# A change to a kernel

A Trainium2 kernel in raw Bass. Each change is traced through the code before it is run; then its result is given, and at the end why.

## The inputs

From the reference program:

~~~python
kernel_name = 'mk_decoder_preln_d1_seqx_r8_d9ac2f'
~~~

The reference program's inputs, by name, type and shape:

~~~text
x: float32 [1, 1024, 128]
ctx_768: float32 [1, 6404, 96]
L0_attn_Wqvk: float32 [128, 384]
L0_attn_Wo: float32 [128, 128]
L0_xattn_Wq: float32 [128, 128]
L0_xattn_bq: float32 [128]
L0_xattn_Wk: float32 [96, 128]
L0_xattn_bk: float32 [128]
L0_xattn_Wv: float32 [96, 128]
L0_xattn_bv: float32 [128]
L0_xattn_Wo: float32 [128, 128]
L0_xattn_bo: float32 [128]
L0_ffn_router_w: float32 [128, 8]
L0_ffn_router_b: float32 [8]
L0_ffn_W1: float32 [8, 128, 512]
L0_ffn_b1: float32 [8, 512]
L0_ffn_W2: float32 [8, 512, 128]
L0_ffn_b2: float32 [8, 128]
~~~

## The kernel

This version passes the check below. Parts that the changes do not touch are left out, as marked.

~~~python
from contextlib import ExitStack
import concourse.bass as bass
from concourse import mybir
F32 = mybir.dt.float32
F32R = mybir.dt.float32r
BF16 = mybir.dt.bfloat16
I32 = mybir.dt.int32
U32 = mybir.dt.uint32
ACT = mybir.ActivationFunctionType
ALU = mybir.AluOpType
AX = mybir.AxisListType
SEQ, D = 1024, 128
H = 16
HD = D // H
KV, C = 6404, 96
P = 128
NBLK = SEQ // P
HALF = 512
NHALF = SEQ // HALF
KT = KV // P
TAIL = KV - KT * P
QUADS, LANES = 4, 4
ROWS = 32
COPIES = 4
PARTS = 2
Q_SIGNS = (-1.0, 1.0, -1.0, 1.0)
K_SIGNS = (-1.0, -1.0, 1.0, 1.0)
# ... lines 28 to 33 stand in the diff
MASKED = -1e30
# ... lines 35 to 38 left out
SIDE_BANK = 6
OUT_BANK = 7
SLOTS = 15
FFN_RING = 4
HID_BANKS = 3
CHAIN_BANK = 3
LAG = 2
CHUNK = 4
KRING = 3
CT_RING = 4
NCHUNK = -(-KV // (CHUNK * P))
PIECES = ((0, 13), (13, 26), (26, 38), (38, 50))
PIECE = 13 * P
PIECE_RING = 5
K_SELF = PIECE_RING * PIECE - QUADS * SEQ
K_SELF_PIECE = K_SELF // PIECE
LOADS = NHALF * QUADS * len(PIECES)
# ... lines 56 to 99 left out
PLANS = (self_plan(), cross_plan())
SELF_GROUPS, NEXT_SLOT = score_groups(((len(PLANS[0][0]), (3, 3)),), 0)
BESIDE = 198
# ... lines 103 to 109 stand in the diff
def n_groups(ph):
    return len(GROUPS[ph])
def place(ph, at):
    first, _, psum, slot = GROUPS[ph][GROUP_OF[ph][at]]
# ... lines 114 to 130 left out
    first, w, _, _ = GROUPS[0][group]
    blocks = sorted((col, place(0, at)[1]) for at in range(first, first + w)
                    for _, t, half, q0, n, col in PLANS[0][0][at][1] if half * HALF + q0 == t * P)
# ... lines 134 to 150 left out
PROJ_AT, ROWS_AT, PLAIN_AT = 13, 19, 22
TAIL_AT = (10, 37)
NORMS_AT, COLUMNS_AT = 42, 45
# ... lines 154 to 163 stand in the diff
    last = max(i for i, (_, ((g, t, half, *_),)) in enumerate(PLANS[1][0]) if load_of(half, g, t) == load)
    return GROUP_OF[1][last] + 1
def decoder_layer(nc, x, ctx, wqvk, wo_s, wq, bq, wk, bk, wv, bv, wo_x, bo, rw, rb, w1, b1, w2, b2, out):
    stack = ExitStack()
    with stack:
        def sb(name, shape, dt=F32):
            return stack.enter_context(nc.sbuf_tensor(name, shape, dt))
        def sem(name):
            return stack.enter_context(nc.semaphore(name))
        x_sb = sb("x_sb", [P, NBLK, D])
        xn = sb("xn", [P, NBLK, D])
        xnT = sb("xnT", [P, SEQ])
        attnT = sb("attnT", [P, SEQ])
        heads = sb("heads", [P, SEQ // 32, QUADS, HD])
        ctx_region = sb("ctx_region", [P, KT * C])
        ctx_sb = ctx_region[:, :].rearrange("p (t c) -> p t c", c=C)
        w2_sb = ctx_region[:, 0:E * NF * D].rearrange("p (e f d) -> p e f d", e=E, f=NF)
        ctail = sb("ctail", [TAIL, C])
        w1_region = sb("w1_region", [P, E * FF])
        ctxT = w1_region[0:C + 1, 0:CT_RING * CHUNK * P].rearrange("p (r c) -> p r c", r=CT_RING)
        w1_sb = w1_region[:, :].rearrange("p (e f) -> p e f", e=E)
        ctailT = sb("ctailT", [C + 1, H, TAIL])
        kparts_bc = sb("kparts_bc", [P, 2, PARTS, CHUNK * P])
# ... lines 187 to 189 left out
        v_self = sb("v_self", [P, H, NBLK, VC])
        v_gen = sb("v_gen", [P, KT + 1, VC])
        k_ring = sb("k_ring", [P, PIECE_RING * PIECE], F32R)
        k_self = k_ring[:, K_SELF:].rearrange("p (g c) -> p g c", g=QUADS)
        q_all = sb("q_all", [P, QUADS, SEQ], F32R)
        q_gen = sb("q_gen", [ROWS, P], F32R)
        k_gen = (k_ring[0:ROWS, K_SELF:K_SELF + SEQ], k_ring[0:ROWS, 0:KV])
# ... lines 197 to 202 stand in the diff
        wqvk_sb = sb("wqvk_sb", [D, 3 * D])
        wos_sb = sb("wos_sb", [D, D])
        wq_sb = sb("wq_sb", [D, D])
        w_quads = sb("w_quads", [D, 3, QUADS, LANES, COPIES, HD])
        wk_sb = sb("wk_sb", [C + 1, D])
        wv_sb = sb("wv_sb", [C + 1, D])
        wox_sb = sb("wox_sb", [D, D])
        bq_sb = sb("bq_sb", [D, 1])
        bq_quads = sb("bq_quads", [P, QUADS])
# ... lines 212 to 215 left out
        b1_sb = sb("b1_sb", [P, E * NF])
        b2_sb = sb("b2_sb", [E, D])
        b2T_sb = sb("b2T_sb", [D, E])
        ident = sb("ident", [P, P])
        causal = sb("causal", [P, P])
# ... lines 221 to 223 left out
        row_no = sb("row_no", [P, 1], I32)
# ... lines 225 to 231 stand in the diff
        rstd = sb("rstd", [P, NBLK])
        newton = sb("newton", [P, NBLK])
        rden = sb("rden", [P, NHALF, HALF // 32])
# ... lines 235 to 238 left out
            [:, after_squares:after_squares + PARTS * CHUNK * P].rearrange("p (i c) -> p i c", i=PARTS)
# ... lines 240 to 246 stand in the diff
        uneven = sb("uneven", [P, NCHUNK])
# ... lines 248 to 256 left out
        top_at = sb("top_at", [P, NBLK, 8], U32)
        top_f = sb("top_f", [P, NBLK, 2])
        gates = sb("gates", [P, NBLK, 2])
        gap = sb("gap", [P, NBLK])
        gap_exp = sb("gap_exp", [P, NBLK])
        expert_no = sb("expert_no", [P, NBLK, E])
# ... lines 263 to 268 stand in the diff
        psum = stack.enter_context(nc.psum_tensor("psum", [P, 8, HALF], F32))
        def bank(b):
            return psum[:, b, :]
        ks_dram = nc.dram_tensor("ks_parts", (H * ROWS, SEQ), F32).ap()
# ... lines 273 to 290 stand in the diff
            s[name] = sem(name)
        L = []
        for phase in ("self", "cross"):
# ... lines 294 to 302 stand in the diff
        tiles_of = (NBLK, KT)
        def verdict_of(eng, ph):
            eng.wait_ge(s["bounded_made"], ph + 1)
# ... lines 306 to 311 stand in the diff
        @block.sync
        def _(sp):
# ... lines 314 to 370 left out
                sp.sem_inc(G[ph]["stored"], 16)
# ... lines 372 to 395 left out
                sp.wait_ge(L[0]["qk_done"], n_groups(0))
            def load_general_self():
# ... lines 398 to 400 left out
                sp.wait_ge(G[0]["parts"], 32)
# ... lines 402 to 405 left out
            sp.wait_ge(s["tail_done"], 1)
# ... lines 407 to 412 stand in the diff
                    load_piece(load)
            early = [load for load in range(PIECE_RING, LOADS) if piece_scored(load - PIECE_RING) <= PART_AT]
            load_pieces(early)
            def load_general_cross():
                sp.wait_ge(L[1]["qk_done"], PART_AT + 2)
# ... lines 418 to 420 left out
                store_parts(1, qc_dram, q_all[:, :, :])
# ... lines 422 to 439 stand in the diff
                sp.dma_start(out_v[:, 4 * hf:4 * hf + 4, :], result[:, 4 * hf:4 * hf + 4, :]).then_inc(s["out_stored"], 16)
            sp.wait_ge(s["out_stored"], 16 * NHALF)
        @block.gpsimd
        def _(pool):
            made = {}
            def after(ins, what="pool_step"):
                made[what] = made.get(what, 0) + 1
                ins.then_inc(s[what], 1)
                pool.wait_ge(s[what], made[what])
# ... lines 449 to 458 left out
            after(pool.affine_select(out=causal[:, :], in_=causal[:, :], compare_op=ALU.is_ge, fill=0.0, base=0,
                               pattern=[[1, P]], channel_multiplier=-1), "consts_made")
            for t, width, n in ((head_rows, HD, H), (tail_rows, TAIL, H), (lane_rows, ROWS, LANES)):
                after(pool.memset(t[:, :], 1.0))
                after(pool.affine_select(out=t[:, :], in_=t[:, :], compare_op=ALU.is_ge, fill=0.0, base=0,
                                         pattern=[[-width, n]], channel_multiplier=1))
                after(pool.affine_select(out=t[:, :], in_=t[:, :], compare_op=ALU.is_ge, fill=0.0, base=width - 1,
# ... lines 466 to 471 stand in the diff
            n_v = (NBLK, KT + 1)
            def nothing_to_load():
                pool.nop()
            def load_v_general(ph):
                if ph == 0:
                    pool.memset(mask_wide, 0.0).then_inc(G[0]["tail"], 1)
                    pool.wait_ge(G[0]["tail"], 1)
                    pool.affine_select(out=mask_wide, in_=mask_wide, compare_op=ALU.is_ge, fill=MASKED, base=SEQ - P,
                                       pattern=[[-1, 2 * SEQ - P]], channel_multiplier=1).then_inc(G[0]["mask"], 1)
                    pool.wait_ge(G[0]["mask"], 1)
                with pool.Fori(0, H) as h:
                    pool.wait_ge(G[ph]["round"], h * NBLK + 1)
                    pool.tensor_copy(v_gen[:, 0:n_v[ph], :],
                                     v_all[ph][:, bass.ds(h, 1), :, :].rearrange("p a t c -> p (a t) c"))\
                        .then_inc(G[ph]["v"], 1)
                pool.wait_ge(G[ph]["round"], H * NBLK + 1)
# ... lines 488 to 497 stand in the diff
                act.activation(dst, src, ACT.Copy).then_inc(done, n)
            def norm_transposed(hf, sem, n):
                act.wait_ge(s["normT_ps"], n)
                evac(xnT[:, hf * HALF:(hf + 1) * HALF], bank(hf), s[sem])
# ... lines 502 to 573 left out
            def general_exponentials(ph):
                nc_, keys = chunks_of[ph], keys_of[ph]
                with act.Fori(0, H) as h:
                    with act.Fori(0, NBLK) as b:
# ... lines 578 to 583 left out
                        for c in range(nc_):
# ... lines 585 to 592 left out
                            ins.then_inc(G[ph]["turned"], 1)
# ... lines 594 to 597 left out
            def general_cross():
                general_exponentials(1)
# ... lines 600 to 607 stand in the diff
                act.activation(hidden[:, n % FFN_RING, :], bank(n % HID_BANKS), ACT.Relu,
                               bias=b1_sb[:, e * NF + f:e * NF + f + 1]).then_inc(s["hid_relu"], 1)
# ... lines 610 to 612 left out
        def _(dve):
            made = {}
            def step(ins, what="dve_step"):
                made[what] = made.get(what, 0) + 1
                ins.then_inc(s[what], 1)
                dve.wait_ge(s[what], made[what])
# ... lines 619 to 641 left out
            dve.wait_ge(s["rows_made"], 1)
# ... lines 643 to 649 stand in the diff
                stats_of(hf)
            normalise_rows(0, NHALF)
# ... lines 652 to 718 left out
            def rows_turned(hf, base=2, src=SIDE_BANK):
                dve.wait_ge(s["normT_ps"], base + hf + 1)
                dve.tensor_copy(xnT[:, hf * HALF:(hf + 1) * HALF], bank(src)).then_inc(s["normT_done"], 1)
# ... lines 722 to 725 left out
            def query_parts(m):
# ... lines 727 to 729 left out
                step(dve.tensor_scalar(x_low, bank(SIDE_BANK), bq_quads[:, g:g + 1], low[:, 0:1], ALU.add, ALU.mult),
                     "qquad_step")
# ... lines 732 to 738 stand in the diff
                def unit(n):
                    g, hf, batches, _ = ends[n]
                    dve.wait_ge(L[ph]["pv_batches"], batches)
                    dve.transpose(turned[:, hf, :], bank(sum_bank(ph, hf, g))).then_inc(L[ph][f"turned{hf}"], 1)
                    kept[hf] += 1
                    dve.wait_ge(L[ph][f"turned{hf}"], kept[hf])
# ... lines 745 to 755 left out
                if ph == 0:
                    for group in range(n_groups(0)):
                        if group in MASKED_GROUPS:
                            dve.wait_ge(L[0]["exp_done"], group + 1)
                            for at, n_at, col in diagonals(group):
                                here = probs[:, at:at + n_at, col:col + P]
                                ins = dve.tensor_tensor(here, here, causal[:, :].unsqueeze(1).to_broadcast([P, n_at, P]),
                                                        ALU.mult)
                            ins.then_inc(L[0]["masked"], 1)
                        while n < len(ends) and ends[n][3] + 1 <= group:
                            unit(n)
                            n += 1
# ... lines 768 to 773 stand in the diff
                    n += 1
            def general_rows(ph):
# ... lines 776 to 790 left out
                with dve.Fori(0, H) as h:
                    with dve.Fori(0, NBLK) as b:
# ... lines 793 to 796 left out
                        for c in range(nc_):
# ... lines 798 to 800 left out
                            if ph == 0:
                                at = b * -P + ((NBLK - 1) * P + c * HALF)
                                ins = dve.scalar_tensor_tensor(raw(c, w), src, scale, mask_wide[:, bass.ds(at, w)],
# ... lines 804 to 830 left out
                        dve.tensor_scalar(neg_max[:, :], neg_max[:, :], -1.0, None, ALU.mult).then_inc(G[ph]["maxed"], 1)
# ... lines 832 to 851 left out
                    dve.sem_inc(G[ph]["mask"], 1)
# ... lines 853 to 899 left out
            def router_rows(hf, src):
                dve.wait_ge(s["router_ps"], hf + 1)
                step(dve.tensor_scalar(logitsT[:, hf * HALF:(hf + 1) * HALF], bank(src)[0:E, :], rb_sb[:, 0:1], None,
                                       ALU.add), "logitsT_done")
            def two_experts(hf, src):
                here = slice(4 * hf, 4 * hf + 4)
                dve.wait_ge(s["logits_ps"], hf + 1)
                step(dve.tensor_copy(logits[:, here, :], bank(src)[:, 0:4 * E].rearrange("p (b e) -> p b e", e=E)))
                for b in range(4 * hf, 4 * hf + 4):
                    ins = dve.max(top[:, b, :], logits[:, b, :])
                step(ins)
# ... lines 911 to 917 stand in the diff
                dve.wait_ge(s["gap_exp_done"], hf + 1)
                step(dve.tensor_scalar(gates[:, here, 1], gap_exp[:, here], 1.0, None, ALU.add))
# ... lines 920 to 928 stand in the diff
                dve.wait_ge(s["combineT_ps"], hf + 1)
                step(dve.tensor_copy(gatesT[:, hf, :], bank(src)[0:E, :]), "combineT_done")
            def first_half_routed():
# ... lines 932 to 935 left out
                two_experts(0, SIDE_BANK)
                two_gates(0)
# ... lines 938 to 944 stand in the diff
                made.update(before_cross)
                general_rows(1)
# ... lines 947 to 978 stand in the diff
            def transpose_norm(hf, n, dst):
                pe.wait_ge(s["norm_done"], n)
                for b in range(4 * hf, 4 * hf + 4):
                    mm = pe.transpose(bank(dst)[:, b % 4 * P:(b % 4 + 1) * P], xn[:, b, :], ident[:, :])
                mm.then_inc(s["normT_ps"], 1)
# ... lines 984 to 1162 left out
                pe.sem_inc(G[ph]["round"], 1)
# ... lines 1164 to 1222 left out
            def project_heads(base, hf, w_sb, dst):
                pe.wait_ge(s["attnT_done"], base + hf + 1)
                for b in range(4):
                    mm = pe.matmul(bank(dst)[:, b * D:(b + 1) * D], attnT[:, hf * HALF + b * P:hf * HALF + (b + 1) * P],
                                   w_sb[:, :], start=True, stop=True)
                mm.then_inc(s["proj_ps"], 1)
# ... lines 1229 to 1282 left out
            def route(hf, src):
                pe.wait_ge(s["normT_done"], 4 + hf + 1)
                pe.matmul(bank(src)[0:E, :], rw_sb[:, :], xnT[:, hf * HALF:(hf + 1) * HALF],
                          start=True, stop=True).then_inc(s["router_ps"], 1)
            def turn_logits(hf, src):
                pe.wait_ge(s["logitsT_done"], hf + 1)
                for b in range(4):
                    mm = pe.transpose(bank(src)[:, b * E:(b + 1) * E],
                                      logitsT[:, hf * HALF + b * P:hf * HALF + (b + 1) * P], ident[0:E, 0:E])
                mm.then_inc(s["logits_ps"], 1)
            def turn_gates(hf, src):
                pe.wait_ge(s["combine_done"], hf + 1)
                for b in range(4 * hf, 4 * hf + 4):
                    mm = pe.transpose(bank(src)[0:E, b % 4 * P:(b % 4 + 1) * P], combine[:, b, :], ident[:, :])
                mm.then_inc(s["combineT_ps"], 1)
            def turn_biases():
# ... lines 1299 to 1309 stand in the diff
                              start=False, stop=True)
                general(1)
                for group in sorted(first_routed):
                    first_routed[group]()
# ... lines 1314 to 1348 stand in the diff
                if n in second_routed:
                    second_routed[n]()
# ... lines 1351 to 1368 left out
~~~

## The check

Each version is built for the chip and then run in the instruction-level simulator with its race detector on. The run must end, and the outputs must be finite and agree with the reference within bounds. A version can fail by a data race, a semaphore race, a deadlock, NaN or inf, wrong values, a read of memory that it has not written, or a refusal by the build. The simulator fills memory that was never written with NaN and refuses most reads of bytes that still belong to an earlier tile.

## Change 1, to the kernel above

~~~diff
--- before.py
+++ after.py
@@ -28,6 +28,8 @@
 VC = HD + 1
 E, FF = 8, 512
 NF = FF // P
+BLOCKS = 2 * HALF // P + E - 1
+EARLY = 11
 SELF_SCALE = float(D) ** -0.5
 CROSS_SCALE = float(HD) ** -0.5
 EPS = 1e-5
@@ -103,7 +105,7 @@
 FIRST_BANKS = QUADS * KT * LANES
 BESIDE_AGAIN = 36 * 3
 CROSS_GROUPS, _ = score_groups(((BESIDE, (3, 3)), (FIRST_BANKS - BESIDE, (4, 3)), (BESIDE_AGAIN, (3, 3)),
-                                (len(PLANS[1][0]) - FIRST_BANKS - BESIDE_AGAIN, (4, 3))), NEXT_SLOT)
+                                (len(PLANS[1][0]) - FIRST_BANKS - BESIDE_AGAIN, (3, 3))), NEXT_SLOT)
 GROUPS = (SELF_GROUPS, CROSS_GROUPS)
 GROUP_OF = [[n for n, (_, w, _, _) in enumerate(groups) for _ in range(w)] for groups in GROUPS]
 BATCH_LAG = (1, 0)
@@ -154,10 +156,19 @@
 CLEAR_AT = 52
 PART_AT = CLEAR_AT + 1
 SUMMED_AT = unit_ends(1)[QUADS - 1][3]
-PROJ2_AT, ROWS2_AT, ROUTER_AT, LOGITS_AT, GAP_AT, GATES_AT, BIAS_AT, CLEAR2_AT = (
-    SUMMED_AT + n for n in (3, 12, 14, 16, 21, 27, 29, 32))
+PROJ2_AT, ROWS2_AT, ROUTER_AT, LOGITS_AT, GAP_AT, GATES_AT, BIAS_AT = (
+    SUMMED_AT + n for n in (3, 12, 14, 16, 21, 27, 29))
 assert GROUPS[1][SUMMED_AT + 35][1] == 3
-PROJ3_AT, ROWS3_AT, ROUTER3_AT, LOGITS3_AT, GAP3_AT, GATES3_AT, OUT_AT = 2, 8, 11, 14, 18, 24, 45
+B2_AT, COUNT_AT, TURN_AT, HIDDEN_AT = (SUMMED_AT + n for n in (33, 37, 60, 78))
+BLOCK_STEP, OUTPUT_STEP = 16, 8
+ROUTER3_AT, LOGITS3_AT, GAP3_AT, GATES3_AT = 1, 3, 4, 7
+MEET_AT = 3
+BLOCK_STEPS = ([("biases", 0), ("counts", 0)] + [("turned", q) for q in range(-(-BLOCKS // 4))] +
+               [(what, j) for j in range(EARLY) for what in ("hidden", "output")] + [("hidden", EARLY)] +
+               [(what, j + n) for j in range(EARLY, BLOCKS - 1) for n, what in ((1, "hidden"), (0, "output"))] +
+               [("output", BLOCKS - 1)])
+def block_step(what, n=0):
+    return BLOCK_STEPS.index((what, n)) + 1
 def load_of(half, g, t):
     return (half * QUADS + g) * len(PIECES) + piece_of(t)
 def piece_scored(load):
@@ -197,6 +208,8 @@
         probs = sb("probs", [P, SLOTS, HALF])
         gate_rows = probs[:, FFN_RING:FFN_RING + E, :]
         hidden = probs[:, 0:FFN_RING, :]
+        q_space = q_all[:, :, 0:HALF].bitcast(F32)
+        k_space = k_ring[:, 2 * PIECE:2 * PIECE + 4 * HALF].bitcast(F32).rearrange("p (n c) -> p n c", c=HALF)
         ptail = sb("ptail", [P, SEQ])
         turned = sb("turned", [P, NHALF, HALF])
         high = turned
@@ -225,7 +238,8 @@
         row_bit = sb("row_bit", [P, 2], I32)
         low = sb("low", [P, 2])
         q_sign = sb("q_sign", [P, 1])
-        gatesT = kparts_bc[0:E, 0]
+        gatesT = w_quads[0:E, :, :, :, :, :].rearrange("p w g r j d -> p (w g r j d)")[:, 0:NHALF * HALF]\
+            .rearrange("p (h q) -> p h q", h=NHALF)
         stats = sb("stats", [P, NBLK, 6])
         mv = sb("mv", [P, NBLK, 2])
         var = sb("var", [P, NBLK])
@@ -240,7 +254,27 @@
         kparts = [kparts_a, kparts_bc[:, 0], kparts_bc[:, 1]]
         sq_x = kparts_bc[:, 0, 0, :].bitcast(BF16)
         x_high, x_plain, x_low = kparts_bc[:, 0, 1, :], kparts_bc[:, 1, 0, :], kparts_bc[:, 1, 1, :]
-        rest = x_low
+        blocks = kparts_bc[:, :, :, :].rearrange("p a i c -> p (a i c)").rearrange("p (j d) -> p j d", d=D)
+        v_space = v_self[:, :, :, :].rearrange("p h t v -> p (h t v)")
+        rest = v_space[:, 0:HALF]
+        ones = sb("ones", [P, P])
+        zeros = sb("zeros", [P, D])
+        below = sb("below", [P, E, E])
+        block_no = sb("block_no", [P, BLOCKS + 1])
+        one = sb("one", [P, 2, 4, E])
+        both = sb("both", [P, 5, E])
+        n_blocks = sb("n_blocks", [P, E], I32)
+        n_blocks_f = sb("n_blocks_f", [P, E])
+        begins = sb("begins", [P, E])
+        at_row = sb("at_row", [P, 4, E])
+        at_pick = sb("at_pick", [P, 2, 4, E])
+        slot_f = sb("slot_f", [P, 2, 4])
+        slots = sb("slots", [P, 2 * 4], U32)
+        expert_f = sb("expert_f", [P, BLOCKS + 1])
+        expert_at = sb("expert_at", [1, BLOCKS + 1], I32)
+        begun = sb("begun", [P, BLOCKS + 1, E])
+        b1_pick = v_space[:, HALF:HALF + (BLOCKS + 1) * NF * E].rearrange("p (j f e) -> p j f e", f=NF, e=E)
+        b1_blocks = sb("b1_blocks", [P, BLOCKS + 1, NF])
         norm_cols = sb("norm_cols", [P, 6])
         verdict = sb("verdict", [1, 6])
         bounded = sb("bounded", [1, 2], I32)
@@ -263,6 +297,8 @@
         pick = logits
         combine = top
         logitsT = attnT[0:E, :]
+        block_hidden = (ptail[:, 0:HALF], turned[:, 0, :])
+        got = (heads[:, 0:HALF // 32, :, :].rearrange("p c g d -> p (c g d)"), attnT[:, 0:HALF])
         yT = turned
         result = xn
         mask_wide = ptail[:, 0:SEQ - P // 2].bitcast(BF16)
@@ -273,18 +309,21 @@
         qs_dram = nc.dram_tensor("qs_parts", (H * ROWS, SEQ), F32).ap()
         kc_dram = nc.dram_tensor("kc_parts", (PARTS, D, KV), F32).ap()
         qc_dram = nc.dram_tensor("qc_parts", (H * ROWS, SEQ), F32).ap()
-        gates_dram = nc.dram_tensor("gate_rows", (NHALF, E, HALF), F32).ap()
+        gates_dram = nc.dram_tensor("gate_rows", (E, HALF), F32).ap()
+        xs_dram = nc.dram_tensor("block_rows", (BLOCKS * P, D), F32).ap()
+        ys_dram = nc.dram_tensor("block_outputs", (BLOCKS * P, D), F32).ap()
         heads_dram = nc.dram_tensor("heads_gen", (H, SEQ, HD), F32).ap()
         s = {}
         for name in (
             "x_loaded0 x_loaded1 wself_loaded ctx_loaded0 ctx_loaded1 ctx_loaded2 ctx_loaded3 wctx_loaded ctail_loaded wlate_loaded wffn_loaded "
-            "ident_made rows_made consts_made outs_cleared ones_made low_made bq_made dve_step wself_quads wcross_quads "
+            "ident_made rows_made consts_made outs_cleared ones_made dve_step wself_quads wcross_quads "
             "norm_done normT_ps normT_done qkself_ps qkquad_ps qkquad_high qkquad_split vself_ps vself_done "
             "ctxT_ps ctxT_done ctailT_done kctx_ps kctx_first kctx_split vctx_ps vctx_done tail_done ktail_loaded "
             "attnT_done proj_ps qcross_ps qquad_ps qquad_step qquad_split tail_ps tail_exp "
             "b_ps b_done router_ps logitsT_done logits_ps y_scaled gap_done gap_exp_done combine_done combineT_ps combineT_done "
             "gates_stored gate_rows0 gate_rows1 hid_ps hid_relu hid_used yT_done y_ps out_done out_stored "
             "sq_self norms_self sq_ctx norms_ctx sq_cross norms_cross cols_done colsT_ps bounded_made "
+            "block_ps block_done picked experts_made xs_cleared rows_moved weights0 weights1 weights2 weights3 "
             "pool_step kctx_stored0 kctx_stored1 kctx_stored2 ktail_made "
             "k_loaded0 k_loaded1 k_loaded2 k_loaded3 k_loaded4"
         ).split():
@@ -294,9 +333,10 @@
             L.append({n: sem(f"{phase}_{n}") for n in (
                 "qk_done exp_done masked pv_batches turned0 turned1 rden0 rden1 kept").split()})
         G = [{n: sem(f"general{ph}_{n}") for n in (
-            "parts kq q v mask round scored copied maxed exped tail turned_ps turned pv dve attn "
-            "uniform nan_ps stored heads step").split()} for ph in range(2)]
+            "parts kq q v mask round scored copied maxed exped tail turned_ps turned pv dve "
+            "uniform stored heads " + ("", "nan_ps step")[ph]).split()} for ph in range(2)]
         SC = [SELF_SCALE, CROSS_SCALE]
+        N_CONSTS = 1 + 3 + 2 + 4 + BLOCKS + 1 + E
         LATE = 7 + 2 * LANES + QUADS * LANES
         keys_of = (SEQ, KV)
         chunks_of = [-(-n // HALF) for n in keys_of]
@@ -306,6 +346,15 @@
             return eng.value_load(bounded[0:1, ph:ph + 1], min_val=0, max_val=1)
         def choose(eng, ph, fast, general):
             eng.cond(verdict_of(eng, ph), fast, general)
+        ROWS_PLACED = 16 * 2 * 4
+        ROWS_LOADED = ROWS_PLACED + 16
+        OUTPUTS_STORED = ROWS_LOADED + 16 * 3
+        OUTPUTS_BACK = OUTPUTS_STORED + 16 * 2 * 4
+        def weights_of(j):
+            if j < EARLY + 2:
+                return q_space[:, j % 2 * 2], q_space[:, j % 2 * 2 + 1], s[f"weights{j % 2}"], 32 * (j // 2 + 1)
+            n = j - EARLY - 2
+            return k_space[:, 2 * n], k_space[:, 2 * n + 1], s[f"weights{2 + n}"], 32
         def raw(c, w=HALF):
             return probs[:, c, 0:w]
         block = stack.enter_context(nc.Block())
@@ -407,6 +456,9 @@
             sp.wait_ge(s["vctx_done"], NCHUNK)
             sp.dma_start(w1_sb, w1.rearrange("e d f -> d e f")).then_inc(s["wffn_loaded"], 16)
             sp.dma_start(w2_sb, w2.rearrange("e (f p) d -> p e f d", p=P)).then_inc(s["wffn_loaded"], 16)
+            sp.wait_ge(s["consts_made"], N_CONSTS)
+            sp.dma_start(xs_dram.rearrange("(j p) d -> p j d", p=P), zeros[:, :].unsqueeze(1).to_broadcast([P, BLOCKS, D]))\
+                .then_inc(s["xs_cleared"], 16)
             def load_pieces(loads):
                 for load in loads:
                     sp.wait_ge(L[1]["qk_done"], piece_scored(load - PIECE_RING))
@@ -422,18 +474,14 @@
                 sp.wait_ge(G[1]["parts"], 16)
                 general_head_loop(1, kc_dram, qc_dram)
             choose(sp, 1, lambda: load_pieces(range(PIECE_RING + len(early), LOADS)), load_general_cross)
-            for hf in range(NHALF):
-                sp.wait_ge(s["combineT_done"], hf + 1)
-                sp.dma_start(gates_dram[hf], gatesT[:, hf, :]).then_inc(s["gates_stored"], 16)
-                sp.wait_ge(s["gates_stored"], 16 * (hf + 1))
-                for n in range(2):
-                    if hf == 0:
-                        sp.wait_ge(s["attnT_done"], 4)
-                    else:
-                        sp.wait_ge(s["y_scaled"], E // 2 * (n + 1))
-                    these = slice(E // 2 * n, E // 2 * (n + 1))
-                    sp.dma_start(gate_rows[:, these, :], gates_dram[hf, these, :].unsqueeze(0)
-                                 .to_broadcast([P, E // 2, HALF])).then_inc(s[f"gate_rows{n}"], 16)
+            sp.wait_ge(s["combineT_done"], 2)
+            sp.dma_start(gates_dram, gatesT[:, 1, :]).then_inc(s["gates_stored"], 16)
+            sp.wait_ge(s["gates_stored"], 16)
+            sp.wait_ge(s["attnT_done"], 4)
+            for n in range(2):
+                these = slice(E // 2 * n, E // 2 * (n + 1))
+                sp.dma_start(gate_rows[:, these, :], gates_dram[these, :].unsqueeze(0)
+                             .to_broadcast([P, E // 2, HALF])).then_inc(s[f"gate_rows{n}"], 16)
             out_v = out[0].rearrange("(b p) d -> p b d", p=P)
             for hf in range(NHALF):
                 sp.wait_ge(s["out_done"], hf + 1)
@@ -466,6 +514,14 @@
                                    pattern=[[width, n]], channel_multiplier=-1), "consts_made")
             after(pool.memset(share[:, :], 1.0 / KV), "consts_made")
             after(pool.memset(ktail_quads[:, :].bitcast(F32), 0.0), "consts_made")
+            after(pool.memset(ones[:, :], 1.0), "consts_made")
+            after(pool.memset(zeros[:, :], 0.0), "consts_made")
+            after(pool.memset(both[:, 4, :], 0.0), "consts_made")
+            after(pool.memset(below[:, :, :], 1.0))
+            after(pool.affine_select(out=below[:, :, :], in_=below[:, :, :], compare_op=ALU.is_ge, fill=0.0, base=-1,
+                                     pattern=[[1, E], [-1, E]], channel_multiplier=0), "consts_made")
+            for j in range(BLOCKS + 1):
+                after(pool.memset(block_no[:, j:j + 1], float(j)), "consts_made")
             for e in range(E):
                 after(pool.memset(expert_no[:, :, e], float(e)), "consts_made")
             v_all = (v_self, v_ctx)
@@ -488,10 +544,47 @@
                 pool.wait_ge(G[ph]["v"], H)
             pool.wait_ge(s["vself_done"], 2)
             choose(pool, 0, nothing_to_load, lambda: load_v_general(0))
+            def to_experts(fast):
+                pool.wait_ge(s["xs_cleared"], 16)
+                pool.wait_ge(s["block_done"], block_step("counts"))
+                for n in range(2 * 4):
+                    pool.indirect_dma_start(xs_dram[:, :], bass.IndirectOffsetOnAxis(slots[:, n:n + 1], 0),
+                                            xn[:, n % 4, :], None).then_inc(s["rows_moved"], 16)
+                pool.wait_ge(s["rows_moved"], ROWS_PLACED)
+                pool.dma_start(blocks[:, 0:BLOCKS, :], xs_dram.rearrange("(j p) d -> p j d", p=P))\
+                    .then_inc(s["rows_moved"], 16)
+                pool.wait_ge(s["rows_moved"], ROWS_LOADED)
+                pool.wait_ge(s["wffn_loaded"], 32)
+                pool.wait_ge(s["experts_made"], 1)
+                def store(first, n):
+                    pool.dma_start(ys_dram.rearrange("(j p) d -> p j d", p=P)[:, first:first + n, :],
+                                   blocks[:, first:first + n, :]).then_inc(s["rows_moved"], 16)
+                for j in range(BLOCKS):
+                    w1_at, w2_at, loaded, _ = weights_of(j)
+                    if 2 <= j < EARLY + 2:
+                        pool.wait_ge(s["block_ps"], block_step("output", j - 2))
+                    elif j == EARLY + 2 and fast:
+                        pool.wait_ge(L[1]["qk_done"], piece_scored(LOADS - len(PIECES)))
+                    e = pool.value_load(expert_at[0:1, j:j + 1], min_val=0, max_val=E - 1)
+                    pool.dma_start(w1_at, w1_region[:, bass.ds(e * FF, FF)]).then_inc(loaded, 16)
+                    pool.dma_start(w2_at, ctx_region[:, bass.ds(e * NF * D, NF * D)]).then_inc(loaded, 16)
+                    if j == EARLY - 1:
+                        pool.wait_ge(s["block_done"], block_step("output", EARLY - 4))
+                        store(0, EARLY - 3)
+                pool.wait_ge(s["block_done"], block_step("output", EARLY - 1))
+                store(EARLY - 3, 3)
+                pool.wait_ge(s["block_done"], block_step("output", BLOCKS - 1))
+                store(EARLY, BLOCKS - EARLY)
+                pool.wait_ge(s["rows_moved"], OUTPUTS_STORED)
+                for n in range(2 * 4):
+                    pool.indirect_dma_start(got[n // 4][:, n % 4 * D:(n % 4 + 1) * D], None, ys_dram[:, :],
+                                            bass.IndirectOffsetOnAxis(slots[:, n:n + 1], 0)).then_inc(s["rows_moved"], 16)
+            def general_cross():
+                load_v_general(1)
+                to_experts(False)
             pool.wait_ge(s["vctx_done"], NCHUNK)
             pool.wait_ge(s["tail_done"], 1)
-            choose(pool, 1, nothing_to_load, lambda: load_v_general(1))
-        N_CONSTS = 1 + 3 + 2 + E
+            choose(pool, 1, lambda: to_experts(True), general_cross)
         @block.scalar
         def _(act):
             def evac(dst, src, done, n=1):
@@ -600,8 +693,23 @@
                 gap_exponentials(0)
             choose(act, 1, lambda: exponentials(1, PART_AT, n_groups(1)), general_cross)
             act.wait_ge(s["b_done"], 1)
-            for n in range(NHALF * E * NF):
-                e, f = n // NF % E, n % NF
+            act.wait_ge(s["experts_made"], 2)
+            def late_relu(j):
+                act.wait_ge(s["block_ps"], block_step("hidden", j))
+                for f in range(NF):
+                    ins = act.activation(block_hidden[j % 2][:, f * P:(f + 1) * P], bank(j % 2)[:, f * P:(f + 1) * P],
+                                         ACT.Relu, bias=b1_blocks[:, j, f:f + 1])
+                ins.then_inc(s["block_done"], 1)
+            def late_output(j):
+                act.wait_ge(s["block_ps"], block_step("output", j))
+                evac(blocks[:, j, :], bank(2)[:, (j - EARLY) * D:(j - EARLY + 1) * D], s["block_done"])
+            late_relu(EARLY)
+            for j in range(EARLY + 1, BLOCKS):
+                late_relu(j)
+                late_output(j - 1)
+            late_output(BLOCKS - 1)
+            for n in range(E * NF):
+                e, f = n // NF, n % NF
                 act.wait_ge(s["hid_ps"], n + 1)
                 if n >= FFN_RING:
                     act.wait_ge(s["hid_used"], n - FFN_RING + 1)
@@ -643,7 +751,7 @@
             for n, bit in enumerate((3, 4)):
                 ins = dve.tensor_scalar(row_bit[:, n:n + 1], row_no[:, :], 1 << bit, bit, ALU.bitwise_and, ALU.logical_shift_right)
             step(ins)
-            step(dve.tensor_copy(low[:, :], row_bit[:, :]), "low_made")
+            step(dve.tensor_copy(low[:, :], row_bit[:, :]))
             step(dve.tensor_scalar(q_sign[:, :], low[:, 0:1], 2.0, -1.0, ALU.mult, ALU.add))
             for hf in range(NHALF):
                 dve.wait_ge(s[f"x_loaded{hf}"], 16)
@@ -732,7 +840,7 @@
                 step(dve.tensor_tensor(q_all[:, g, hf * HALF:(hf + 1) * HALF], x_low, x_high, ALU.subtract), "qquad_split")
             def signed_biases():
                 dve.wait_ge(s["wlate_loaded"], 16 * LATE)
-                step(dve.tensor_scalar(bq_quads[:, :], bq_quads[:, :], q_sign[:, 0:1], None, ALU.mult), "bq_made")
+                step(dve.tensor_scalar(bq_quads[:, :], bq_quads[:, :], q_sign[:, 0:1], None, ALU.mult), "dve_step")
             def normalise(ph, beside=None):
                 ends = unit_ends(ph)
                 kept = [0, 0]
@@ -768,6 +876,10 @@
                         if group in beside:
                             beside[group]()
                 while n < len(ends):
+                    if ph == 1 and n >= QUADS:
+                        for group in sorted(block_work):
+                            if ends[n - 1][3] <= group < ends[n][3]:
+                                block_work[group]()
                     unit(n)
                     if ph == 1 and n == QUADS - 1:
                         beside()
@@ -911,7 +1023,8 @@
                 for b in range(4 * hf, 4 * hf + 4):
                     ins = dve.max_index(top_at[:, b, :], top[:, b, :], logits[:, b, :])
                 step(ins)
-                dve.tensor_copy(top_f[:, here, :], top_at[:, here, 0:2])
+                step(dve.tensor_copy(top_f[:, here, :], top_at[:, here, 0:2]))
+                step(dve.tensor_scalar(top_f[:, here, :], top_f[:, here, :], float(E - 1), None, ALU.min))
                 dve.tensor_tensor(gap[:, here], top[:, here, 1], top[:, here, 0], ALU.subtract).then_inc(s["gap_done"], 1)
             def two_gates(hf):
                 here = slice(4 * hf, 4 * hf + 4)
@@ -920,9 +1033,9 @@
                 step(dve.reciprocal(gates[:, here, 0], gates[:, here, 1]))
                 step(dve.tensor_tensor(gates[:, here, 1], gap_exp[:, here], gates[:, here, 0], ALU.mult))
                 for k, dst in ((0, combine), (1, pick)):
-                    step(dve.tensor_tensor(dst[:, here, :], expert_no[:, here, :],
+                    step(dve.tensor_tensor(one[:, k, :, :], expert_no[:, here, :],
                                            top_f[:, here, k:k + 1].to_broadcast([P, 4, E]), ALU.is_equal))
-                    step(dve.tensor_tensor(dst[:, here, :], dst[:, here, :],
+                    step(dve.tensor_tensor(dst[:, here, :], one[:, k, :, :],
                                            gates[:, here, k:k + 1].to_broadcast([P, 4, E]), ALU.mult))
                 step(dve.tensor_tensor(combine[:, here, :], combine[:, here, :], pick[:, here, :], ALU.add), "combine_done")
             def gates_turned(hf, src):
@@ -938,7 +1051,56 @@
                 gates_turned(0, SIDE_BANK)
                 dve.wait_ge(s["b_ps"], 1)
                 dve.tensor_copy(b1_sb[:, :], bank(SIDE_BANK)[:, 0:E * NF])
-                dve.tensor_copy(b2T_sb[:, :], bank(SIDE_BANK)[:, E * NF:E * NF + E]).then_inc(s["b_done"], 1)
+                step(dve.tensor_copy(b2T_sb[:, :], bank(SIDE_BANK)[:, E * NF:E * NF + E]), "b_done")
+                step(dve.tensor_tensor(both[:, 0:4, :], one[:, 0, :, :], one[:, 1, :, :], ALU.add), "picked")
+                dve.wait_ge(s["block_ps"], block_step("biases"))
+                step(dve.tensor_tensor(x_sb[:, 0:4, :], bank(SIDE_BANK).rearrange("p (b d) -> p b d", d=D),
+                                       x_sb[:, 0:4, :], ALU.add), "block_done")
+                places_of_rows()
+            def places_of_rows():
+                dve.wait_ge(s["block_ps"], block_step("counts"))
+                counts = bank(SIDE_BANK)[:, 0:5 * E].rearrange("p (b e) -> p b e", e=E)
+                step(dve.tensor_scalar(n_blocks[:, :], counts[:, 4, :], float(P - 1), None, ALU.add))
+                step(dve.tensor_scalar(n_blocks[:, :], n_blocks[:, :], P.bit_length() - 1, None, ALU.logical_shift_right))
+                step(dve.tensor_copy(n_blocks_f[:, :], n_blocks[:, :]))
+                step(dve.tensor_tensor(begun[:, 0:E, :], below[:, :, :], n_blocks_f[:, :].unsqueeze(1).to_broadcast([P, E, E]),
+                                       ALU.mult))
+                step(dve.tensor_reduce(begins[:, :], begun[:, 0:E, :], AX.X, ALU.add))
+                step(dve.scalar_tensor_tensor(at_row[:, :, :], begins[:, :].unsqueeze(1).to_broadcast([P, 4, E]), float(P),
+                                              counts[:, 0:4, :], ALU.mult, ALU.add))
+                step(dve.tensor_tensor(at_pick[:, :, :, :], one[:, :, :, :],
+                                       at_row[:, :, :].unsqueeze(1).to_broadcast([P, 2, 4, E]), ALU.mult))
+                step(dve.tensor_reduce(slot_f[:, :, :], at_pick[:, :, :, :], AX.X, ALU.add))
+                step(dve.tensor_scalar(slots[:, :], slot_f[:, :, :].rearrange("p k b -> p (k b)"), -1.0, None, ALU.add),
+                     "block_done")
+                step(dve.tensor_tensor(begun[:, :, 0:E - 1], begins[:, 1:E].unsqueeze(1).to_broadcast([P, BLOCKS + 1, E - 1]),
+                                       block_no[:, :].unsqueeze(2).to_broadcast([P, BLOCKS + 1, E - 1]), ALU.is_le))
+                step(dve.tensor_reduce(expert_f[:, :], begun[:, :, 0:E - 1], AX.X, ALU.add))
+                step(dve.tensor_copy(expert_at[:, :], expert_f[0:1, :]), "experts_made")
+                step(dve.tensor_tensor(begun[:, :, :], expert_no[:, 0, :].unsqueeze(1).to_broadcast([P, BLOCKS + 1, E]),
+                                       expert_f[:, :].unsqueeze(2).to_broadcast([P, BLOCKS + 1, E]), ALU.is_equal))
+                step(dve.tensor_tensor(b1_pick, begun[:, :, :].unsqueeze(2).to_broadcast([P, BLOCKS + 1, NF, E]),
+                                       b1_sb[:, :].rearrange("p (e f) -> p f e", f=NF).unsqueeze(1)
+                                       .to_broadcast([P, BLOCKS + 1, NF, E]), ALU.mult))
+                step(dve.tensor_reduce(b1_blocks[:, :, :], b1_pick, AX.X, ALU.add), "experts_made")
+            def block_rows_turned(q):
+                dve.wait_ge(s["block_ps"], block_step("turned", q))
+                n = min(4, BLOCKS - 4 * q)
+                dve.tensor_copy(blocks[:, 4 * q:4 * q + n, :], bank(SIDE_BANK)[:, 0:n * D].rearrange("p (j d) -> p j d", d=D))\
+                    .then_inc(s["block_done"], 1)
+            def block_relu(j):
+                dve.wait_ge(s["block_ps"], block_step("hidden", j))
+                for f in range(NF):
+                    ins = dve.tensor_scalar(block_hidden[j % 2][:, f * P:(f + 1) * P], bank(SIDE_BANK)[:, f * P:(f + 1) * P],
+                                            b1_blocks[:, j, f:f + 1], 0.0, ALU.add, ALU.max)
+                ins.then_inc(s["block_done"], 1)
+            def block_output(j):
+                dve.wait_ge(s["block_ps"], block_step("output", j))
+                dve.tensor_copy(blocks[:, j, :], bank(SIDE_BANK)[:, 0:D]).then_inc(s["block_done"], 1)
+            block_work = {TURN_AT + 4 * q: (lambda q=q: block_rows_turned(q)) for q in range(-(-BLOCKS // 4))}
+            for j in range(EARLY):
+                block_work[HIDDEN_AT + BLOCK_STEP * j] = lambda j=j: block_relu(j)
+                block_work[HIDDEN_AT + BLOCK_STEP * j + OUTPUT_STEP] = lambda j=j: block_output(j)
             before_cross = dict(made)
             def general_cross():
                 made.clear()
@@ -947,32 +1109,41 @@
                 for hf in range(NHALF):
                     heads_turned(hf)
                 first_half_routed()
+                for group in sorted(block_work):
+                    block_work[group]()
             choose(dve, 1, lambda: normalise(1, first_half_routed), general_cross)
             def second_half_rows():
                 residual(2, 1, CHAIN_BANK)
                 normalise_rows(1)
-            second_half = {0: lambda: rows_turned(1, 4, CHAIN_BANK), 1: lambda: router_rows(1, CHAIN_BANK),
-                           2: lambda: two_experts(1, CHAIN_BANK), 4: lambda: two_gates(1),
-                           5: lambda: gates_turned(1, CHAIN_BANK)}
             def output(hf):
-                dve.wait_ge(s["y_ps"], hf + 1)
+                dve.wait_ge(s["y_ps"], 1)
                 dve.tensor_tensor(result[:, 4 * hf:4 * hf + 4, :], bank(CHAIN_BANK).rearrange("p (b d) -> p b d", d=D),
                                   x_sb[:, 4 * hf:4 * hf + 4, :], ALU.add).then_inc(s["out_done"], 1)
+            def first_half_together():
+                dve.wait_ge(s["rows_moved"], OUTPUTS_BACK)
+                of = [t.rearrange("p (b d) -> p b d", d=D) for t in got]
+                for k in range(2):
+                    ins = dve.tensor_tensor(of[k], of[k], gates[:, 0:4, k:k + 1].to_broadcast([P, 4, D]), ALU.mult)
+                step(ins)
+                step(dve.tensor_tensor(of[0], of[0], of[1], ALU.add))
+                step(dve.tensor_tensor(result[:, 0:4, :], of[0], x_sb[:, 0:4, :], ALU.add), "out_done")
             second_half_rows()
-            for m in range(NHALF * E):
-                hf, e = m // E, m % E
-                dve.wait_ge(s[f"gate_rows{e // (E // 2)}"], 16 * (hf + 1))
-                dve.wait_ge(s["hid_used"], (m + 1) * NF)
-                dst = yT[:, hf, :] if e == 0 else rest[:, :]
-                step(dve.scalar_tensor_tensor(dst, bank(6 + m % 2), b2T_sb[:, e:e + 1], gate_rows[:, e, :],
+            rows_turned(1, 4, CHAIN_BANK)
+            router_rows(1, CHAIN_BANK)
+            two_experts(1, CHAIN_BANK)
+            two_gates(1)
+            gates_turned(1, CHAIN_BANK)
+            for e in range(E):
+                dve.wait_ge(s[f"gate_rows{e // (E // 2)}"], 16)
+                dve.wait_ge(s["hid_used"], (e + 1) * NF)
+                dst = yT[:, 1, :] if e == 0 else rest[:, :]
+                step(dve.scalar_tensor_tensor(dst, bank(4 + e % 4), b2T_sb[:, e:e + 1], gate_rows[:, e, :],
                                               ALU.add, ALU.mult), "y_scaled")
                 if e > 0:
-                    step(dve.tensor_tensor(yT[:, hf, :], yT[:, hf, :], rest[:, :], ALU.add),
+                    step(dve.tensor_tensor(yT[:, 1, :], yT[:, 1, :], rest[:, :], ALU.add),
                          "yT_done" if e == E - 1 else "dve_step")
-                if m in second_half:
-                    second_half[m]()
-                if m == E + 2:
-                    output(0)
+                if e == MEET_AT:
+                    first_half_together()
             output(1)
         @block.tensor
         def _(pe):
@@ -1299,11 +1470,68 @@
                 pe.wait_ge(s["combineT_done"], 1)
                 pe.transpose(bank(SIDE_BANK)[:, 0:E * NF], b1_rows[:, :], ident[0:E * NF, 0:E * NF])
                 pe.transpose(bank(SIDE_BANK)[:, E * NF:E * NF + E], b2_sb[:, :], ident[0:E, 0:E]).then_inc(s["b_ps"], 1)
+            def output_biases():
+                pe.wait_ge(s["b_done"], 1)
+                pe.wait_ge(s["combineT_done"], 1)
+                for b in range(4):
+                    mm = pe.matmul(bank(SIDE_BANK)[:, b * D:(b + 1) * D], gatesT[:, 0, b * P:(b + 1) * P], b2_sb[:, :],
+                                   start=True, stop=True)
+                mm.then_inc(s["block_ps"], 1)
+            def count_rows():
+                pe.wait_ge(s["picked"], 1)
+                pe.wait_ge(s["block_done"], block_step("biases"))
+                pe.matmul(bank(SIDE_BANK)[:, 0:5 * E], causal[:, :], both[:, :, :].rearrange("p b e -> p (b e)"),
+                          start=True, stop=False)
+                for b in range(4):
+                    mm = pe.matmul(bank(SIDE_BANK)[:, (b + 1) * E:5 * E], ones[:, :],
+                                   both[:, b:b + 1, :].to_broadcast([P, 4 - b, E]), start=False, stop=(b == 3))
+                mm.then_inc(s["block_ps"], 1)
+            def turn_block_rows(q):
+                pe.wait_ge(s["rows_moved"], ROWS_LOADED)
+                if q:
+                    pe.wait_ge(s["block_done"], block_step("turned", q - 1))
+                for j in range(4 * q, min(4 * q + 4, BLOCKS)):
+                    mm = pe.transpose(bank(SIDE_BANK)[:, j % 4 * P:(j % 4 + 1) * P], blocks[:, j, :], ident[:, :])
+                mm.then_inc(s["block_ps"], 1)
+            def hidden_of_block(j, into):
+                w1_at, _, loaded, value = weights_of(j)
+                pe.wait_ge(loaded, value)
+                for f in range(NF):
+                    mm = pe.matmul(into[:, f * P:(f + 1) * P], w1_at[:, f * P:(f + 1) * P], blocks[:, j, :],
+                                   start=True, stop=True)
+                mm.then_inc(s["block_ps"], 1)
+            def output_of_block(j, into):
+                _, w2_at, _, _ = weights_of(j)
+                for f in range(NF):
+                    mm = pe.matmul(into, block_hidden[j % 2][:, f * P:(f + 1) * P], w2_at[:, f * D:(f + 1) * D],
+                                   start=(f == 0), stop=(f == NF - 1))
+                mm.then_inc(s["block_ps"], 1)
+            def early_hidden(j):
+                if j:
+                    pe.wait_ge(s["block_done"], block_step("output", j - 1))
+                else:
+                    pe.wait_ge(s["block_done"], block_step("turned", -(-BLOCKS // 4) - 1))
+                hidden_of_block(j, bank(SIDE_BANK))
+            def early_output(j):
+                pe.wait_ge(s["block_done"], block_step("hidden", j))
+                output_of_block(j, bank(SIDE_BANK)[:, 0:D])
+            def late_hidden(j):
+                if j - 2 >= EARLY:
+                    pe.wait_ge(s["block_done"], block_step("hidden", j - 2))
+                hidden_of_block(j, bank(j % 2))
+            def late_output(j):
+                pe.wait_ge(s["block_done"], block_step("hidden", j))
+                output_of_block(j, bank(2)[:, (j - EARLY) * D:(j - EARLY + 1) * D])
             first_routed = {PROJ2_AT: lambda: project_heads(2, 0, wox_sb, SIDE_BANK),
                             ROWS2_AT: lambda: transpose_norm(0, 5, SIDE_BANK),
                             ROUTER_AT: lambda: route(0, SIDE_BANK), LOGITS_AT: lambda: turn_logits(0, SIDE_BANK),
                             GATES_AT: lambda: turn_gates(0, SIDE_BANK), BIAS_AT: turn_biases,
-                            CLEAR2_AT: lambda: pe.wait_ge(s["b_done"], 1)}
+                            B2_AT: output_biases, COUNT_AT: count_rows}
+            for q in range(-(-BLOCKS // 4)):
+                first_routed[TURN_AT + 4 * q] = lambda q=q: turn_block_rows(q)
+            for j in range(EARLY):
+                first_routed[HIDDEN_AT + BLOCK_STEP * j] = lambda j=j: early_hidden(j)
+                first_routed[HIDDEN_AT + BLOCK_STEP * j + OUTPUT_STEP] = lambda j=j: early_output(j)
             def general_cross():
                 for r in range(LANES):
                     pe.matmul(bank(OUT_BANK)[ROWS * r:ROWS * r + VC, :], v_ctx[:, r, KT, :], ptail[:, 0:HALF],
@@ -1314,35 +1542,40 @@
             choose(pe, 1, lambda: attention(1, first_routed, PART_AT, n_groups(1)), general_cross)
             pe.wait_ge(s["wffn_loaded"], 32)
             pe.wait_ge(s["b_done"], 1)
+            pe.wait_ge(s["block_done"], block_step("output", EARLY - 1))
             def hidden_units(n):
-                hf, e, f = n // (E * NF), n // NF % E, n % NF
+                e, f = n // NF, n % NF
                 if n >= HID_BANKS:
                     pe.wait_ge(s["hid_relu"], n - HID_BANKS + 1)
-                pe.matmul(bank(n % HID_BANKS), w1_sb[:, e, f * P:(f + 1) * P], xnT[:, hf * HALF:(hf + 1) * HALF],
+                elif n == HID_BANKS - 1:
+                    pe.wait_ge(s["block_done"], block_step("output", BLOCKS - 1))
+                pe.matmul(bank(n % HID_BANKS), w1_sb[:, e, f * P:(f + 1) * P], xnT[:, HALF:2 * HALF],
                           start=True, stop=True).then_inc(s["hid_ps"], 1)
             def expert_output(n):
-                m, f = n // NF, n % NF
-                if f == 0:
-                    if m >= 2:
-                        pe.wait_ge(s["y_scaled"], m - 1)
-                    elif m == 1:
-                        pe.wait_ge(s["attnT_done"], 4)
+                e, f = n // NF, n % NF
+                if f == 0 and e >= 4:
+                    pe.wait_ge(s["y_scaled"], e - 3)
                 pe.wait_ge(s["hid_relu"], n + 1)
-                pe.matmul(bank(6 + m % 2), w2_sb[:, m % E, f, :], hidden[:, n % FFN_RING, :],
+                pe.matmul(bank(4 + e % 4), w2_sb[:, e, f, :], hidden[:, n % FFN_RING, :],
                           start=(f == 0), stop=(f == NF - 1)).then_inc(s["hid_used"], 1)
             def output(hf):
-                pe.wait_ge(s["yT_done"], hf + 1)
-                if hf:
-                    pe.wait_ge(s["out_done"], hf)
+                pe.wait_ge(s["yT_done"], 1)
                 for b in range(4):
                     mm = pe.transpose(bank(CHAIN_BANK)[:, b * P:(b + 1) * P], yT[:, hf, b * P:(b + 1) * P], ident[:, :])
                 mm.then_inc(s["y_ps"], 1)
-            second_routed = {PROJ3_AT: lambda: project_heads(2, 1, wox_sb, CHAIN_BANK),
-                             ROWS3_AT: lambda: transpose_norm(1, 6, CHAIN_BANK),
-                             ROUTER3_AT: lambda: route(1, CHAIN_BANK), LOGITS3_AT: lambda: turn_logits(1, CHAIN_BANK),
-                             GATES3_AT: lambda: turn_gates(1, CHAIN_BANK), OUT_AT: lambda: output(0)}
-            for n in range(NHALF * E * NF + LAG):
-                if n < NHALF * E * NF:
+            late_hidden(EARLY)
+            for j in range(EARLY + 1, BLOCKS):
+                late_hidden(j)
+                late_output(j - 1)
+                if j == EARLY + 1:
+                    project_heads(2, 1, wox_sb, CHAIN_BANK)
+            late_output(BLOCKS - 1)
+            transpose_norm(1, 6, CHAIN_BANK)
+            pe.wait_ge(s["normT_done"], 4 + NHALF)
+            second_routed = {ROUTER3_AT: lambda: route(1, CHAIN_BANK), LOGITS3_AT: lambda: turn_logits(1, CHAIN_BANK),
+                             GATES3_AT: lambda: turn_gates(1, CHAIN_BANK)}
+            for n in range(E * NF + LAG):
+                if n < E * NF:
                     hidden_units(n)
                 if n >= LAG:
                     expert_output(n - LAG)
~~~

### Trace

1. The diff in order.
   - Constants: `BLOCKS` = 2·512/128+7 = 15, `EARLY` = 11. The last cross score groups go from (4,3) to (3,3). New group marks and `BLOCK_STEPS`.
   - Views: `q_space`, `k_space`, `gatesT` in `w_quads`, `blocks` on `kparts_bc`, `rest` and `b1_pick` in `v_self`, `block_hidden`, `got`. About 3.2 KB of small new buffers.
   - DRAM `xs_dram` and `ys_dram`; ten semaphores added and six removed.
   - SP clears `xs_dram` and handles gate rows for half 1 only.
   - Pool adds constants and `to_experts`: scatter, reload, weight copies, stores, gather.
   - ACT adds `late_relu` and `late_output`. DVE adds placement, `block_work` and `first_half_together`.
   - PE adds biases, counts, block turns, early blocks in bank 6, late blocks in banks 0 to 2, and expert banks 4 to 7.

2. Do the views fit? `kparts_bc` has 2·2·512 = 2048 floats, 16 blocks, and 15 are used. `gatesT` takes 1024 of 1536 floats in `w_quads`, its first two of three matrices. `b1_pick` ends at 512+16·4·8 = 1024 of `v_self`'s 16·8·9 = 1152. `k_space` covers 3328 to 5376 of 8320. `got[0]` is 16·4·8 = 512 floats. All fit. The SBUF total cannot be formed, because declarations are left out.

3. Is `N_CONSTS` right? It is 1+3+2+4+16+8 = 34. Increments: causal 1, three row tensors 3, share and ktail 2, then ones, zeros, both and below 4, `block_no` 16, `expert_no` 8. The sum is 34.

4. Is placement correct? `below[e,e']` keeps 1 where e-e'-1 >= 0, so `begins` sums the earlier experts' blocks. `causal` as lhsT gives an inclusive prefix over rows. The `ones` matmuls add block b to columns b+1..4, where slice 4 began as zero, so slice 4 holds totals. Count+127 shifted right by 7 is the ceiling. At most 8+7 = 15 blocks arise. `slots` = 128·begins + prefix - 1 is unique per (row, expert), since the two picks differ. `begun` with `is_le` over experts 1..7 yields the expert number, 0..7. The values hold.

5. Do the step counts match? `BLOCK_STEPS`: biases 1, counts 2, turned 3..6, hidden0 7, output0 8, ..., hidden10 27, output10 28, hidden11 29, hidden12 30, output11 31, hidden13 32, output12 33, hidden14 34, output13 35, output14 36. PE issues `late_hidden(11)`, then (12, out 11), (13, out 12), (14, out 13), out 14: the same order. ACT's loop matches too. DVE makes `block_done` 1..28. ACT starts only after PE has waited for 28, so the two incrementers are ordered.

6. Can the early chain hang? Pool j=2 waits for output 0, which needs only weights0 >= 32. Pool j=12 waits for output 10. The last early mark is SUMMED_AT+78+160+8 = SUMMED_AT+246. Taking 1600 entries (an estimate, as the plans are left out), the cross groups after the sum number about 36+231, so the mark lies inside. DVE runs work marked below `ends[n][3]` before `unit(n)`, in the order PE issues it. No cycle appears in the printed lines.

7. Are weight buffers free? `q_space` holds half-0 queries, and Pool reaches it only after `block_done` 2, past the half-0 sums. Weights for j and j+2 share a slot, guarded by `block_step("output", j - 2)`. Blocks 13 and 14 use ring pieces 2 and 3, guarded by `piece_scored(LOADS - len(PIECES))`, load 28. `load_piece` is left out, so the slot mapping cannot be confirmed, but load n at slot n%5 puts loads 27 and 28 there.

8. DMA ordering: the eight scatters share `rows_moved`, but Pool waits for all 128 before the reload to 144. Three stores bring 192 and eight gathers 320 = `OUTPUTS_BACK`. The weight DMAs total 32 per use. No partial count is used. The scatters write distinct rows of `xs_dram`; whether the detector sees rows or the whole tensor is not printed.

9. Bank 6 in the early phase: `early_hidden(j)` waits for output j-1 and `early_output(j)` for hidden j, so PE writes only after DVE's read. Turn q waits for turn q-1. The bank alternates strictly.

10. Late banks 0 and 1: hidden 11 in bank 1, 12 in 0, 13 in 1 after `block_done` 29, 14 in 0 after 30. Each waits for the `late_relu` that read the bank. The expert loop's bank 2 waits for output 14, and bank 7 is covered by `attnT_done` 4 in `project_heads`.

11. Late bank 2: is it exclusive? PE writes `bank(2)[:, (j - EARLY) * D:(j - EARLY + 1) * D]`, 128 columns per block, all in one 2 KiB bank. PE's only wait in `late_output` is `pe.wait_ge(s["block_done"], block_step("hidden", j))`. ACT reads the same bank in `late_output(j)` through `evac`.
    - PE output 12 waits for 30, while ACT's evacuation of output 11 makes 31. Nothing orders them.
    - PE output 13 waits for 32; the evacuation of output 12 makes 33. Same gap.
    - PE output 14 waits for 34. ACT runs `late_relu(14)`, which makes 34, and directly afterwards `late_output(13)`, which makes 35.

12. Is the overlap only theoretical? In the last trip, one event, `block_done` = 34, releases PE's four matmuls into columns 384..511 of bank 2. The next ACT instruction reads columns 256..383 of it, already released by PE's step 35. Both cover all 128 partitions. The Trainium skill (PSUM page) says a TensorE write and a ScalarE read in one bank and quadrant collide even at disjoint columns, and that the guard must be by bank. Here the only guard is by column.

13. Are later merges ordered? `first_half_together` waits for 320 before reading `got`. `result[:, 0:4]` overwrites `xn` after the scatters and transposes. `logitsT` for half 1 uses columns 512 and up of `attnT`, apart from `got[1]`. These close.

14. Forecast: placement, counts and buffer reuse hold in the printed lines. The fault met first is bank 2, shared by PE's output of block j and ACT's evacuation of block j-1 with no wait between, nearly simultaneous at block 14. The doubt is whether the detector judges by bank or only by bytes. A data race of the bank-conflict kind is the likeliest outcome.

Verdict before the run: it fails with a data race (chance of passing: 42 in 100).

### Result

The version failed with a data race.

~~~text
PsumBankConflict: PSUM bank conflict (core 0): Activation READ(psum) and the earlier PE WRITE(psum) both use PSUM bank 2, partitions 0-31, and nothing orders them: the earlier instruction is PE instruction #4037 and engine Activation is only synchronized with PE instructions through #4027.
Prior Instruction I-11091 :  PE Matmult out=[dt.float32@psum_set+1152:[[4096, 128], [1, 128]]] in=[dt.float32@q_all_set+1152:[[4096, 128], [1, 128]], dt.float32@ptail_set+128:[[1024, 128], [1, 128]]] start_tensor_calc=False stop_tensor_calc=False tile_size=(128, 128) tile_position=(0, 0) 
Current Instruction I-3954 : ACT Activation wait:S[block_ps]>=31 out=[dt.float32@kparts_bc_set+1408:[[2048, 128], [1, 128]]] in=[dt.float32@psum_set+1024:[[4096, 128], [1, 128]], 0, 1, 0] func=ActivationFunctionType.Copy  update:S[block_done]++1
~~~

## Trying a fix

Step 11 found this. ACT's read waiting for `block_ps` 31 is block 11's evacuation into `kparts_bc` at 1408 = 11·128; PE #4037 writes block 12, f = 1, at 1152. PE's `late_output` needs the previous block's evacuation; a spare bank would need more changes.

~~~diff
--- before.py
+++ after.py
@@ -1522,4 +1522,6 @@
             def late_output(j):
                 pe.wait_ge(s["block_done"], block_step("hidden", j))
+                if j > EARLY:
+                    pe.wait_ge(s["block_done"], block_step("output", j - 1))
                 output_of_block(j, bank(2)[:, (j - EARLY) * D:(j - EARLY + 1) * D])
             first_routed = {PROJ2_AT: lambda: project_heads(2, 0, wox_sb, SIDE_BANK),
~~~

PE now waits for `block_done` 31, 33 and 35 before writing outputs 12, 13 and 14, so ACT has finished with bank 2 each time. ACT's evacuation of block j-1 needs only PE output j-1, which PE issued earlier, so no cycle forms. No buffer or count changes. The remaining risk lies after this point: the gathers into `got`, the merge at `MEET_AT` and expert banks 4 to 7, which look ordered in the printed lines. Chance of passing: 77 in 100.

The patched version passed the check.

The run confirms the wait in `late_output`; it was not run on a chip. The patch cures the fault, giving up PE's output of block j beside ACT's copy of block j-1. The forecast's "needs only PE output j-1" is false: ACT first runs `late_relu(j)`, so it also needs hidden j, which PE issues before output j; no cycle forms. Alternating bank 2 with `SIDE_BANK` would be another place to mend; that was not run.

## Why change 1 failed

The rule that decides the case is the PSUM page's in the Trainium skill: two engines may not touch one PSUM bank and quadrant at once, even at disjoint columns, so the guard must be by bank and quadrant, not by column. Before the change bank 2 was a hidden bank here, and PE rewrote it only after `pe.wait_ge(s["hid_relu"], n - HID_BANKS + 1)`, which covered ACT's read.

On a chip, an overlap raises `PSUM_COLLISION`, and the page reports mostly wrong data for the reader. Whether these two overlap in time on a chip is not run.

The trace in hindsight. The forecast was right. Step 11 decided it: its first pair is exactly the reported one. Step 12 worked out the block 14 pair, which the failing run did not reach.

Step 10 is false in "Each waits for the late_relu that read the bank": under `if j - 2 >= EARLY` only hidden 13 and 14 wait (29 and 30); hidden 11 and 12 have no such wait. Step 6 is false in "needs only weights0 >= 32": output 0 also waits for the last block turn and for the ReLU of hidden 0; no cycle forms.

Step 6's 1600 entries and step 7's slot mapping rested on left-out lines. The result settles step 14's doubt: between two engines in PSUM the check judges by bank and quadrant, not bytes. The patched version leaves step 8's scatters unchanged and passes, so the check does not fail on them.

To carry over. When successive results are packed into different columns of one PSUM bank on the same quadrants, with one engine writing the next while another copies out the last, look for a wait that covers the copy itself; a wait for a lower count of the same counter does not.
